# A change to a kernel

A Trainium2 kernel in raw Bass. Each change is traced through the code before it is run; then its result is given, and at the end why.

## The reference

~~~python
import numpy as np
import jax
import jax.numpy as jnp
def _softmax(x, axis=-1):
    return jax.nn.softmax(x, axis=axis)
def _gelu(x):
    return jax.nn.gelu(x, approximate=True)
def _silu(x):
    return jax.nn.silu(x)
def _sigmoid(x):
    return jax.nn.sigmoid(x)
def _layernorm(x, axis=-1, eps=1e-05):
    m = jnp.mean(x, axis=axis, keepdims=True)
    v = jnp.var(x, axis=axis, keepdims=True)
    return (x - m) / jnp.sqrt(v + eps)
def _scatter_add(tgt, idx, src, axis=0):
    return tgt.at[idx].add(src)
def _segment_sum(src, seg, n):
    return jax.ops.segment_sum(src, seg, n)
kernel_name = 'mk_adj_preln_d1_adj_r2_a017d9'
def setup_inputs(seed: int=0):
    np.random.seed(seed)
    _w = jnp.asarray
    def _rec_inputs():
        import jax
        import jax.numpy as jnp
        _gk = jax.random.key(seed)
        x = -0.0002928 + 1 * jax.random.normal(jax.random.fold_in(_gk, 1), (8192, 256), jnp.float32)
        _w = (1.0 + jnp.arange(8192, dtype=jnp.float32)) ** (-0.5)
        _w = _w / _w.mean()
        _pij = jnp.clip(0.000244141 * _w[:, None] * _w[None, :], 0.0, 1.0)
        _a = jax.random.uniform(jax.random.fold_in(_gk, 2), (8192, 8192)) < _pij
        _a = jnp.logical_or(_a, jnp.eye(8192, dtype=bool))
        _af = _a.astype(jnp.float32)
        _af = _af * jax.random.uniform(jax.random.fold_in(_gk, 3), (8192, 8192), jnp.float32, 0.05, 1)
        adj = _af
        return (x, adj)
    x, adj = _rec_inputs()
    def _L0_gnn_setup():
        import jax, jax.numpy as jnp
        import numpy as np
        EPS = 1e-08
        key = jax.random.key(seed)
        k1, k2, k3, k4 = jax.random.split(key, 4)
        N, IN, OUT = (4096, 256, 256)
        x = jax.random.normal(k1, (N, IN), dtype=jnp.float32)
        adj = jax.random.uniform(k2, (N, N), dtype=jnp.float32)
        W = jax.random.normal(k3, (OUT, IN), dtype=jnp.float32) * (1.0 / np.sqrt(IN))
        b = jax.random.normal(k4, (OUT,), dtype=jnp.float32) * 0.01
        return {'x': x, 'adj': adj, 'W': W, 'b': b}
    _L0_gnn_all = _L0_gnn_setup()
    _L0_gnn_in = {k: v for k, v in _L0_gnn_all.items() if k in ('W', 'b')}
    del _L0_gnn_all
    return {'x': x, 'adj': adj, 'L0_gnn_W': _L0_gnn_in['W'], 'L0_gnn_b': _L0_gnn_in['b']}
def reference(x, adj, L0_gnn_W, L0_gnn_b):
    import jax
    import jax.numpy as jnp
    def _L0_gnn_ref(x, adj, W, b):
        import jax, jax.numpy as jnp
        import numpy as np
        EPS = 1e-08
        deg = adj.sum(axis=1)
        dis = (deg + EPS) ** (-0.5)
        a_norm = dis[:, None] * adj * dis[None, :]
        h = a_norm @ x
        return h @ W.T + b
    h = jnp.maximum(_layernorm(x, axis=-1), 0.0)
    x = x + _L0_gnn_ref(h, adj, L0_gnn_W, L0_gnn_b)
    return x
_drawn_inputs = setup_inputs
def setup_inputs(seed=0):
    import zlib
    import numpy as np
    out = dict(_drawn_inputs(seed))
    spreads = {}
    factors = {'L0_gnn_b': 7.393}
    for name, (base, spread) in spreads.items():
        noise = np.random.default_rng([zlib.crc32(name.encode()), seed]).standard_normal(out[name].shape)
        drawn = base * np.exp(spread * noise) if base else spread * noise
        out[name] = jnp.asarray(drawn.astype(out[name].dtype))
    for name, factor in factors.items():
        out[name] = (out[name] * factor).astype(out[name].dtype)
    return out
~~~

## The kernel

This version passes the check below. Parts that the changes do not touch are left out, as marked.

~~~python
from contextlib import ExitStack
import concourse.bass as bass
from concourse import mybir
F32 = mybir.dt.float32
F32R = mybir.dt.float32r
ALU = mybir.AluOpType
ACT = mybir.ActivationFunctionType
AX_X = mybir.AxisListType.X
LN_EPS = 1e-5
DEG_EPS = 1e-8
def gnn_block_kernel(nc, x, adj, W, b, out, part_dram):
    N, FD = x.shape
    T = 128
    B = 32
    Q = T // B
    S = 4
    V = 2
    UC = 1024
    RUN = UC // Q
    M = UC // T
    NC = N // UC
    HC = 2
    G = S * HC
    NQ = N // (S * T)
    QP = NQ // NC
    FH = FD // T
    ONES = 2
    assert QP == 2 and FH == 2 and NC == 8 and M == HC * 4
    L_UNITS = QP * NC * (NC - 1) // 2
    UNITS = L_UNITS + QP * NC * (NC + 1) // 2
    L_TURNS = NQ - QP
    FIRST_M = NC
    D_UNITS = NC + QP * NC * (NC - 1) // 2
    def counted(eng, name, start):
        reg = eng.alloc_register(name)
        eng.reg_mov(reg, start)
        return reg
# ... lines 38 to 42 left out
    with ExitStack() as ctx:
        def sb(name, shape, dt=F32):
            return ctx.enter_context(nc.sbuf_tensor(name, shape, dt))
        def pb(name, shape):
            return ctx.enter_context(nc.psum_tensor(name, shape, F32))
        def sem(name):
            return ctx.enter_context(nc.semaphore(name))
# ... lines 50 to 59 left out
        part = sb("part", [T, S, FD + ONES])
# ... lines 61 to 92 left out
        quad_summed = sem("quad_summed")
        deg_ready = sem("deg_ready")
# ... lines 95 to 106 left out
        nx_scaled = sem("nx_scaled")
        nx_ready = sem("nx_ready")
        hs_hi = sem("hs_hi")
        hs_ready = sem("hs_ready")
        acc_read = sem("acc_read")
        part_stored = sem("part_stored")
        zero_stored = sem("zero_stored")
        tot_loaded = sem("tot_loaded")
        tot_used = sem("tot_used")
        totT_ready = sem("totT_ready")
        fin_ready = sem("fin_ready")
        xb_loaded = sem("xb_loaded")
        xb_ready = sem("xb_ready")
# ... lines 120 to 124 left out
        wT_psum = sem("wT_psum")
        wT_ready = sem("wT_ready")
        ident_ready = sem("ident_ready")
        same_ready = sem("same_ready")
        fills_ready = sem("fills_ready")
        SAME_STEPS = 2 * Q
        FILLS = 6
        block = ctx.enter_context(nc.Block())
        @block.sync
        def _(sp):
            def load_p0(R, c, t, s):
                if t > 0:
                    sp.wait_ge(p0_summed, (t - 1) * S + s + 1)
                sp.dma_start(mt[:, s, :], adj_rows[:, R * S + s, c * UC:(c + 1) * UC]).then_inc(p0_loaded[s], 16)
            def load_m(R, c, u1, v):
                src = [adj_blocks[a, :, bass.ds((R * S + v * V) * Q, V * Q), bass.ds(c, 1), :] for a in range(Q)]
                for a in range(Q):
                    sp.compute_val(src[a].offset * 4)
                if u1 is None:
                    sp.wait_ge(p0_summed, (FIRST_M - 1) * S + (v + 1) * V)
                else:
                    turned = sp.compute_val(u1 * S + (v + 1) * V)
                    sp.wait_ge(tt_ready, turned)
                for a in range(Q):
                    sp.dma_start(mt[a * B:(a + 1) * B, v * V:(v + 1) * V, :].rearrange("i s (b l) -> i (s b) l", b=Q),
                                 src[a].rearrange("i r c l -> i (r c) l")).then_inc(m_loaded[v], 16)
            def load_d(R, c, d1, s):
                src = adj_rows[:, bass.ds(R * S + s, 1), bass.ds(c * UC, UC)]
                sp.compute_val(src.offset * 4)
                if d1 is not None:
                    sp.wait_ge(d_summed, d1 * S + (s + 1))
                sp.dma_start(dt_[:, s:s + 1, :], src).then_inc(d_loaded[s], 16)
            def both(R, i, u1, d1):
                for v in range(S // V):
                    load_m(R, i, u1, v)
                    for s in range(v * V, (v + 1) * V):
                        load_d(R, NC - 1 - i, d1, s)
            u_reg = counted(sp, "sp_u", 0)
            d_reg = counted(sp, "sp_d", NC - 1)
            def loop_both(R, first, end):
                with sp.Fori(first, end) as i:
                    both(R, i, sp.snap(u_reg), sp.snap(d_reg))
                    sp.reg_add(u_reg, u_reg, 1)
                    sp.reg_add(d_reg, d_reg, 1)
            def loop_only_d(R, first, end):
                with sp.Fori(first, end) as i:
                    for s in range(S):
                        load_d(R, NC - 1 - i, sp.snap(d_reg), s)
                    sp.reg_add(d_reg, d_reg, 1)
            def loop_only_m(R, first, end):
                with sp.Fori(first, end) as c:
                    for v in range(S // V):
                        load_m(R, c, sp.snap(u_reg), v)
                    sp.reg_add(u_reg, u_reg, 1)
# ... lines 179 to 183 left out
                        load_p0(R, i, t, s)
            both(QP, 0, None, NC - 1)
            sp.reg_add(d_reg, d_reg, 1)
            loop_only_d(QP, 1, NC - 1)
            loop_both(QP + 1, 0, 1)
            loop_only_d(QP + 1, 1, NC - 1)
            with sp.Fori(2, NC // 2) as P:
                with sp.Fori(0, QP) as h:
                    loop_both(P * QP + h, 0, P)
                    loop_only_d(P * QP + h, P, NC - P)
            with sp.Fori(0, QP) as h:
                loop_both(NC // 2 * QP + h, 0, NC // 2)
            with sp.Fori(NC // 2 + 1, NC) as P:
                with sp.Fori(0, QP) as h:
                    loop_both(P * QP + h, 0, NC - P)
                    loop_only_m(P * QP + h, NC - P, P)
            for v in range(S // V):
                load_m(0, 0, L_UNITS - 1, v)
            sp.reg_mov(u_reg, L_UNITS)
            loop_only_m(0, 1, NC)
            loop_only_m(1, 0, NC)
            with sp.Fori(1, NC) as P:
                with sp.Fori(0, QP) as h:
                    loop_only_m(P * QP + h, P, NC)
        @block.tensor
        def _(pe):
            def products(u, c, k, sums):
                s, half = k // HC, k % HC
                end = 2 * FD + (ONES if sums else 0)
                pe.wait_ge(lo_ready, u * G + (k + 1))
                for j in range(4):
                    tile = bass.ds(c * M + (half * 4 + j), 1)
                    for piece, cols in ((hi, (0, FD)), (hi, (FD, end)), (lo, (FD, end))):
                        last = pe.matmul(acc[s][:, 0:cols[1] - cols[0]], piece[:, k % 4, j * T:(j + 1) * T],
                                         hs[:, tile, cols[0]:cols[1]], start=False, stop=True, skip_group_check=True)
                last.then_inc(pieces_used, 1)
            def clear(turn, s):
                if not (isinstance(turn, int) and turn == 0):
                    pe.wait_ge(acc_read, (turn - 1) * S + (s + 1))
                pe.matmul(acc[s][:, 0:2], zeros[:, :], zeros[:, 0:2], start=True, stop=True, skip_group_check=True)
            def spread(P):
                pe.wait_ge(z_ready, (P + 1) * Q)
                pe.matmul(dis_ps[:, 0:QP * S * Q], same[:, :], z[:, :, :], start=True, stop=True
                          ).then_inc(spread_ready, 1)
            def turn_total(n, s):
                pe.wait_ge(acc_read, (n + L_TURNS) * S + (s + 1))
                for f in range(FH):
                    last = pe.transpose(fin_t[:, f * T:(f + 1) * T], tot[:, s, f * T:(f + 1) * T], ident[:, :])
                last.then_inc(tot_used, 1)
            def times_w(n, s):
                pe.wait_ge(totT_ready, n * S + (s + 1))
                for f in range(FH):
                    last = pe.matmul(fin_o[:, 0:FD], totT[:, f, :], wT[:, f, :], start=(f == 0), stop=(f == FH - 1))
                last.then_inc(fin_ready, 1)
            def unit(u, c, turn=None, finish=None, spreads=None, new_h=False, sums=False):
                if new_h:
                    pe.wait_ge(hs_ready, (c + 1) * M)
                for k in range(G):
                    if turn is not None and k % HC == 0:
                        clear(turn, k // HC)
                    products(u, c, k, sums)
                    if spreads is not None and k == 2:
                        spread(spreads)
                    if finish is not None:
                        if 2 <= k <= 5:
                            times_w(finish, k - 2)
                        if 1 <= k <= 4:
                            turn_total(finish, k - 1)
            pe.wait_ge(ident_ready, 2)
            pe.wait_ge(same_ready, SAME_STEPS)
            pe.wait_ge(fills_ready, FILLS)
            pe.wait_ge(w_loaded, 16)
            for f in range(FH):
                for o in range(FH):
                    last = pe.transpose(fin_t[:, (f * FH + o) * T:(f * FH + o + 1) * T],
                                        w_sb[:, o, f * T:(f + 1) * T], ident[:, :])
            last.then_inc(wT_psum, 1)
            pe.wait_ge(wT_ready, 1)
            spread(0)
            for h in range(QP):
                unit(h, 0, turn=h, new_h=True, sums=True)
            u_reg = counted(pe, "pe_u", QP)
            def next_unit(c, **kw):
                unit(pe.snap(u_reg), c, **kw)
                pe.reg_add(u_reg, u_reg, 1)
            def loop_units(first, end, **kw):
                with pe.Fori(first, end) as c:
                    next_unit(c, **kw)
            with pe.Fori(2, NC) as P:
                for h in range(QP):
                    next_unit(0, turn=P * QP + (h - QP), spreads=P - 1 if h == 0 else None, sums=True)
                    loop_units(1, P, new_h=True, sums=True)
            unit(L_UNITS, 0, turn=L_TURNS, spreads=NC - 1)
            pe.reg_mov(u_reg, L_UNITS + 1)
            loop_units(1, NC, new_h=True)
            next_unit(0, turn=L_TURNS + 1, finish=0)
            loop_units(1, NC)
            with pe.Fori(1, NC - 1) as P:
                for h in range(QP):
                    next_unit(P, turn=P * QP + (h + L_TURNS), finish=P * QP + (h - 1))
                    loop_units(P + 1, NC)
            for h in range(QP):
                R = NQ - QP + h
# ... lines 287 to 291 left out
        def _(act):
            def upper(u, k):
                g = u * G + k
                s, half = k // HC, k % HC
                if half == 0:
                    act.wait_ge(tt_ready, u * S + (s + 1))
                if not (isinstance(u, int) and u == 0 and k < 4):
                    act.wait_ge(pieces_used, g - 3)
                nc.scalar.activation(hi[:, k % 4, :], tt[:, s % 2, half * 4 * T:(half + 1) * 4 * T], ACT.Copy
                                     ).then_inc(hi_ready, 1)
            def sum_d(h, i, d, s):
                act.wait_ge(d_loaded[s], (d + 1) * 16)
                at = bass.ds(s * NC + (NC - 1) - i, 1)
                nc.scalar.activation(dt_[:, s, :], dt_[:, s, :], ACT.Copy, accum_out=dsum[:, h, at]
                                     ).then_inc(d_summed, 1)
            def relu(P):
                act.wait_ge(nx_scaled, (P + 1) * M)
                nc.scalar.activation(nx[:, :, :], nx[:, :, :], ACT.Relu).then_inc(nx_ready, 1)
            def hs_upper(P, m):
                if m == 0:
                    act.wait_ge(disx_ready, (P + 1) * Q)
                    act.wait_ge(nx_ready, P + 1)
                nc.scalar.activation(hs[:, bass.ds(P * M + m, 1), FD:2 * FD], nx[:, m:m + 1, :], ACT.Copy,
                                     scale=disx[:, m:m + 1]).then_inc(hs_hi, 1)
            def copy_total(n, s):
                act.wait_ge(tot_used, n * S + (s + 1))
                nc.scalar.activation(totT[:, :, :], fin_t[:, 0:FD], ACT.Copy).then_inc(totT_ready, 1)
            def scale_rows(n, s):
                act.wait_ge(fin_ready, n * S + (s + 1))
                if s == 0 and not (isinstance(n, int) and n == 0):
                    act.wait_ge(o_ready, n)
                nc.scalar.activation(res[:, s, :], fin_o[:, 0:FD], ACT.Copy, scale=dis[:, bass.ds(n * S + s, 1)]
                                     ).then_inc(res_ready, 1)
            def spill(turn, u, s):
                if s == 0 and not (isinstance(turn, int) and turn == 0):
                    act.wait_ge(part_stored, turn * 16)
                    act.wait_ge(deg_ready, turn)
                act.wait_ge(pieces_used, u * G + HC * (s + 1))
                nc.scalar.activation(part[:, s, :], acc[s][:, 0:FD + ONES], ACT.Copy).then_inc(acc_read, 1)
            READ_AT = [0, 0, 2, 4]
            HS_AFTER = {6: (0, 1, 2), 7: range(3, M)}
            def unit(u, h=None, i=None, d=None, spills=None, finish=None, builds=None, norms=None):
                for k in range(G):
                    if spills is not None:
                        for s in range(S):
                            if READ_AT[s] == k:
                                spill(spills, u - 1, s)
                    upper(u, k)
                    if builds is not None:
                        for m in HS_AFTER.get(k, ()):
                            hs_upper(builds, m)
                    if finish is not None and 3 <= k <= 6:
                        if k > 3:
                            scale_rows(finish, k - 4)
                        copy_total(finish, k - 3)
                    if finish is not None and k == 7:
                        scale_rows(finish, S - 1)
                    if k % HC == HC - 1:
                        s = k // HC
                        if d is not None:
                            sum_d(h, i, d, s)
                if norms is not None:
                    relu(norms)
            u_reg = counted(act, "act_u", QP)
            d_reg = counted(act, "act_d", NC)
            def next_both(h, i, u=None, **kw):
                unit(act.snap(u_reg) if u is None else u, h=h, i=i, d=act.snap(d_reg), **kw)
                if u is None:
                    act.reg_add(u_reg, u_reg, 1)
                act.reg_add(d_reg, d_reg, 1)
            def loop_both(h, first, end):
                with act.Fori(first, end) as i:
                    next_both(h, i)
            def loop_only_d(h, first, end):
                with act.Fori(first, end) as i:
                    for s in range(S):
                        sum_d(h, i, act.snap(d_reg), s)
                    act.reg_add(d_reg, d_reg, 1)
            def loop_only_m(first, end):
                with act.Fori(first, end) as _:
                    unit(act.snap(u_reg))
                    act.reg_add(u_reg, u_reg, 1)
            def sums_free(R):
                act.wait_ge(dsum_clear, R - 1)
            act.wait_ge(fills_ready, FILLS)
            for h in range(QP):
                for i in range(NC // 2):
                    for s in range(S):
                        sum_d(h, i, h * (NC // 2) + i, s)
                if h == 0:
                    relu(0)
                    act.wait_ge(wT_psum, 1)
                    nc.scalar.activation(wT[:, :, :], fin_t[:, :], ACT.Copy).then_inc(wT_ready, 1)
            for m in range(M):
                hs_upper(0, m)
            for h in range(QP):
                sums_free(QP + h)
                next_both(h, 0, u=h, spills=0 if h else None, norms=1 if h == 1 else None)
                loop_only_d(h, 1, NC - 1)
            with act.Fori(2, NC // 2) as P:
                for h in range(QP):
                    sums_free(P * QP + h)
                    next_both(h, 0, spills=P * QP + (h - QP - 1), builds=P - 1 if h == 0 else None, norms=P if h == 1 else None)
                    loop_both(h, 1, P)
                    loop_only_d(h, P, NC - P)
            P = NC // 2
            for h in range(QP):
                sums_free(P * QP + h)
                next_both(h, 0, spills=P * QP + (h - QP - 1), builds=P - 1 if h == 0 else None, norms=P if h == 1 else None)
                loop_both(h, 1, P)
            with act.Fori(NC // 2 + 1, NC - 1) as P:
                for h in range(QP):
                    sums_free(P * QP + h)
                    next_both(h, 0, spills=P * QP + (h - QP - 1), builds=P - 1 if h == 0 else None, norms=P if h == 1 else None)
                    loop_both(h, 1, NC - P)
                    loop_only_m(NC - P, P)
            P = NC - 1
            for h in range(QP):
                sums_free(P * QP + h)
                next_both(h, 0, spills=P * QP + (h - QP - 1), builds=P - 1 if h == 0 else None, norms=P if h == 1 else None)
                loop_only_m(1, P)
            unit(L_UNITS, spills=L_TURNS - 1, builds=NC - 1)
            act.reg_mov(u_reg, L_UNITS + 1)
            def next_unit(**kw):
                unit(act.snap(u_reg), **kw)
                act.reg_add(u_reg, u_reg, 1)
            loop_only_m(1, NC)
            next_unit(finish=0)
            loop_only_m(1, NC)
            with act.Fori(1, NC - 1) as P:
                for h in range(QP):
                    next_unit(finish=P * QP + (h - 1))
                    loop_only_m(P + 1, NC)
            for h in range(QP):
                unit(UNITS - QP + h, finish=NQ - QP + h - 1)
# ... lines 427 to 430 left out
        def _(dve):
            def turn_slot(u, s):
                if s % V == 0:
                    dve.wait_ge(m_loaded[s // V], (u + 1) * (16 * Q))
                nc.vector.transpose(tt[:, s % 2, :].rearrange("p (m b i) -> p b m i", m=M, b=Q),
                                    mt[:, s, :].rearrange("p (b m j) -> p b m j", b=Q, m=M)).then_inc(tt_ready, 1)
            def lower(u, k):
                s, half = k // HC, k % HC
                dve.wait_ge(hi_ready, u * G + (k + 1))
                nc.vector.tensor_tensor(lo[:, k % 4, :], tt[:, s % 2, half * 4 * T:(half + 1) * 4 * T],
                                        hi[:, k % 4, :].bitcast(F32), ALU.subtract).then_inc(lo_ready, 1)
            def add_sums(turn, h):
                dve.wait_ge(acc_read, (turn + 1) * S)
                dve.wait_ge(quad_summed, turn + (QP + 1))
                nc.vector.tensor_tensor(deg[:, h, :], deg[:, h, :], part[:, :, FD], ALU.add).then_inc(deg_ready, 1)
            def full(n, u, s):
                dve.wait_ge(tot_loaded, (n + 1) * 16)
                dve.wait_ge(pieces_used, u * G + HC * (s + 1))
                nc.vector.tensor_tensor(tot[:, s, :], tot[:, s, :], acc[s][:, 0:FD], ALU.add).then_inc(acc_read, 1)
            def quad_sums(P, h, d):
                if not (isinstance(P, int) and P == 0):
                    dve.wait_ge(dege_ready, P)
                dve.wait_ge(d_summed, d * S)
                nc.vector.tensor_reduce(deg[:, h, :], dsum[:, h, :].rearrange("p (s c) -> p s c", c=NC),
                                        AX_X, ALU.add).then_inc(quad_summed, 1)
                dve.wait_ge(quad_summed, P * QP + (h + 1))
                nc.vector.memset(dsum[:, h, :], 0.0).then_inc(dsum_clear, 1)
            def deg_eps(P):
                if isinstance(P, int) and P == 0:
                    dve.wait_ge(quad_summed, QP)
                else:
                    dve.wait_ge(deg_ready, P * QP)
                nc.vector.tensor_scalar(dege[:, :], deg[:, :, :].rearrange("p h s -> p (h s)"), DEG_EPS, None, ALU.add
                                        ).then_inc(dege_ready, 1)
            def fill_z(P):
                if not (isinstance(P, int) and P == 0):
                    dve.wait_ge(spread_ready, P)
                dve.wait_ge(disq_ready, P + 1)
                for b_ in range(Q):
                    p = slice(b_ * B, (b_ + 1) * B)
                    nc.vector.tensor_copy(z[p, b_, :], disq[p, :]).then_inc(z_ready, 1)
                nc.vector.tensor_copy(dis[:, bass.ds(P * (QP * S), QP * S)], disq[:, :]).then_inc(dis_ready, 1)
            def x_stats(P, ms):
                for m in ms:
                    if m == 0:
                        dve.wait_ge(nx_loaded, (P + 1) * (16 * Q))
                    nc.vector.bn_stats(stats[:, m, :], nx[:, m, :]).then_inc(stats_done, 1)
            def x_aggr(P):
                for m in range(M):
                    nc.vector.bn_aggr(mv[:, m, :], stats[:, m, :]).then_inc(mv_done, 1)
            def x_var(P):
                dve.wait_ge(mv_done, (P + 1) * M)
                nc.vector.tensor_scalar(vare[:, :], mv[:, :, 1], LN_EPS, None, ALU.add).then_inc(vare_ready, 1)
            def x_scale(P, ms):
                for m in ms:
                    if m == 0:
                        dve.wait_ge(rstd_ready, P + 1)
                    nc.vector.tensor_scalar(nx[:, m, :], nx[:, m, :], mv[:, m, 0:1], rstd[:, m:m + 1],
                                            ALU.subtract, ALU.mult).then_inc(nx_scaled, 1)
            def place_dis(P):
                dve.wait_ge(spread_ready, P + 1)
                for a in range(Q):
                    p = slice(a * B, (a + 1) * B)
                    nc.vector.tensor_copy(disx[p, :].rearrange("p (r b) -> p r b", b=Q),
                                          dis_ps[p, 0:Q * QP * S].rearrange("p (b r) -> p r b", b=Q)
                                          [:, a * HC:(a + 1) * HC, :]).then_inc(disx_ready, 1)
            def hs_lower(P, ms):
                for m in ms:
                    dve.wait_ge(hs_hi, P * M + (m + 1))
                    tile = bass.ds(P * M + m, 1)
                    nc.vector.scalar_tensor_tensor(out=hs[:, tile, 0:FD], in0=nx[:, m:m + 1, :],
                                                   scalar=disx[:, m:m + 1], in1=hs[:, tile, FD:2 * FD].bitcast(F32),
                                                   op0=ALU.mult, op1=ALU.subtract).then_inc(hs_ready, 1)
            READ_AT = [0, 1, 2, 4]
            HS_AFTER = {6: (0, 1, 2), 7: range(3, M)}
            def unit(u, h=None, spills=None, finish=None, builds=None, norms=None, ends=False):
                for k in range(G):
                    if k in READ_AT:
                        s = READ_AT.index(k)
                        if finish is not None:
                            full(finish, u - 1, s)
                    if norms is not None and k == 2:
                        dve.wait_ge(stats_done, (norms + 1) * M)
                    if spills is not None and k == 4:
                        add_sums(spills, h)
                    if builds is not None:
                        if k == 4:
                            deg_eps(builds)
                        if k == 5:
                            fill_z(builds)
                        if k == 6:
                            place_dis(builds)
                    lower(u, k)
                    if norms is not None and 5 <= k <= 6:
                        x_scale(norms, range((k - 5) * M // 2, (k - 4) * M // 2))
                    if k % HC == 0 and not (ends and k + HC == G):
                        if not (isinstance(u, int) and u == 0 and k == 0):
                            dve.wait_ge(lo_ready, u * G + k)
                        turn_slot(u, k // HC + 1) if k + HC < G else turn_slot(u + 1, 0)
                    if norms is not None:
                        if k < 2:
                            x_stats(norms, range(k * M // 2, (k + 1) * M // 2))
                        if k == 2:
                            x_aggr(norms)
                        if k == 3:
                            x_var(norms)
                    if builds is not None:
                        hs_lower(builds, HS_AFTER.get(k, ()))
            u_reg = counted(dve, "dve_u", QP)
            d_reg = counted(dve, "dve_d", NC + QP * (NC - 1))
            def next_unit(**kw):
                unit(dve.snap(u_reg), **kw)
                dve.reg_add(u_reg, u_reg, 1)
            def loop_units(first, end):
                with dve.Fori(first, end) as _:
                    next_unit()
            dve.wait_ge(fills_ready, FILLS)
            for h in range(QP):
                for i in range(NC // 2):
# ... lines 550 to 562 left out
            deg_eps(0)
            fill_z(0)
            place_dis(0)
            hs_lower(0, range(M))
            turn_slot(0, 0)
            for h in range(QP):
                unit(h, h=0, spills=0 if h else None, norms=1 if h else None)
                quad_sums(1, h, NC + (NC - 1) * (h + 1))
            with dve.Fori(2, NC) as P:
                for h in range(QP):
                    next_unit(h=1 - h, spills=P * QP + (h - QP - 1), builds=P - 1 if h == 0 else None,
                              norms=P if h == 1 else None)
                    loop_units(1, P)
                    with dve.Fori(P, NC) as i:
                        dve.reg_add(d_reg, d_reg, 1)
                    quad_sums(P, h, dve.snap(d_reg))
            unit(L_UNITS, h=1, spills=L_TURNS - 1, builds=NC - 1)
            dve.reg_mov(u_reg, L_UNITS + 1)
            loop_units(1, NC)
            dve.wait_ge(dis_ready, NC)
            next_unit(finish=0)
            loop_units(1, NC)
            with dve.Fori(1, NC - 1) as P:
                for h in range(QP):
                    next_unit(finish=P * QP + (h - 1))
                    loop_units(P + 1, NC)
            for h in range(QP):
                unit(UNITS - QP + h, finish=NQ - QP + h - 1, ends=(h == QP - 1))
# ... lines 591 to 593 left out
        def _(pool):
            def load_nx(P):
                if not (isinstance(P, int) and P == 0):
                    pool.wait_ge(hs_ready, P * M)
                for a in range(Q):
                    pool.dma_start(nx[a * B:(a + 1) * B, :, :],
                                   x_cols[bass.ds(P, 1), a].rearrange("c j m f -> (c j) m f")
                                   ).then_inc(nx_loaded, 16)
            def power_var(P):
                pool.wait_ge(vare_ready, P + 1)
                nc.gpsimd.tensor_tensor(rstd[:, :], vare[:, :], mhalf[:, 0:M], ALU.pow).then_inc(rstd_ready, 1)
            def power_deg(P):
                pool.wait_ge(dege_ready, P + 1)
                nc.gpsimd.tensor_tensor(disq[:, :], dege[:, :], mhalf[:, :], ALU.pow).then_inc(disq_ready, 1)
            def store_part(R):
                pool.wait_ge(acc_read, (R - (QP - 1)) * S)
                pool.dma_start(part_dram[:, bass.ds(R * S, S), :], part[:, :, 0:FD]).then_inc(part_stored, 16)
            def load_tot(n):
                if not (isinstance(n, int) and n == 0):
                    pool.wait_ge(tot_used, n * S)
                pool.dma_start(tot, part_dram[:, bass.ds(n * S, S), :]).then_inc(tot_loaded, 16)
            def load_xb(n, v):
                if not (isinstance(n, int) and n < 2):
                    pool.wait_ge(o_stored, (n - 1) * 16)
                pool.dma_start(xb[v], x_rows[:, bass.ds(n * S, S), :]).then_inc(xb_loaded, 16)
            def add_bias(n, v):
                pool.wait_ge(xb_loaded, (n + 1) * 16)
                bias = b_bc[:, :].rearrange("p (s f) -> p s f", s=1).to_broadcast([T, S, FD])
                nc.gpsimd.tensor_tensor(xb[v], xb[v], bias, ALU.add).then_inc(xb_ready, 1)
            def output(n, v):
                pool.wait_ge(xb_ready, n + 1)
                pool.wait_ge(res_ready, n * S + S)
                nc.gpsimd.tensor_tensor(xb[v], xb[v], res, ALU.add).then_inc(o_ready, 1)
                pool.wait_ge(o_ready, n + 1)
                if isinstance(n, int):
                    rows = n * S
                else:
                    pool.reg_add(out_reg, out_reg, S)
                    rows = pool.snap(out_reg, min_val=S, max_val=(NQ - 2) * S)
                pool.dma_start(out_rows[:, bass.ds(rows, S), :], xb[v]).then_inc(o_stored, 16)
            load_nx(0)
            pool.dma_start(w_sb[:, :, :], W.rearrange("(q p) f -> p q f", p=T)).then_inc(w_loaded, 16)
            pool.dma_start(b_bc[:, :], b.partition_broadcast(T)).then_inc(b_loaded, 16)
            nc.gpsimd.memset(z[:, :, :], 0.0).then_inc(fills_ready, 1)
            nc.gpsimd.memset(hs[:, :, 2 * FD:2 * FD + ONES].bitcast(F32), 1.0).then_inc(fills_ready, 1)
            nc.gpsimd.memset(dsum[:, :, :], 0.0).then_inc(fills_ready, 1)
            nc.gpsimd.memset(mhalf[:, :], -0.5).then_inc(fills_ready, 1)
            nc.gpsimd.memset(zeros[:, :].bitcast(F32), 0.0).then_inc(fills_ready, 1)
            nc.gpsimd.memset(part[:, :, :], 0.0).then_inc(fills_ready, 1)
            nc.gpsimd.memset(ident[:, :], 0.0).then_inc(ident_ready, 1)
            nc.gpsimd.memset(same[:, :], 0.0).then_inc(same_ready, 1)
            pool.wait_ge(ident_ready, 1)
            nc.gpsimd.affine_select(out=ident[:, :], in_=ident[:, :], compare_op=ALU.not_equal, fill=1.0, base=0,
                                    pattern=[[-1, T]], channel_multiplier=1).then_inc(ident_ready, 1)
            for n, off in enumerate(range(-(Q - 1), Q)):
                pool.wait_ge(same_ready, n + 1)
                nc.gpsimd.affine_select(out=same[:, :], in_=same[:, :], compare_op=ALU.not_equal, fill=1.0,
                                        base=off * B, pattern=[[-1, T]], channel_multiplier=1
                                        ).then_inc(same_ready, 1)
            pool.wait_ge(fills_ready, FILLS)
            for R in range(QP):
                pool.dma_start(part_dram[:, R * S:(R + 1) * S, :], part[:, :, 0:FD]).then_inc(zero_stored, 16)
            pool.wait_ge(zero_stored, 16 * QP)
            power_var(0)
            power_deg(0)
            load_nx(1)
            power_var(1)
            store_part(QP)
            with pool.Fori(2, NC) as P:
                power_deg(P - 1)
                store_part(P * QP - 1)
                load_nx(P)
                power_var(P)
                store_part(P * QP)
            power_deg(NC - 1)
            store_part(NQ - 1)
            pool.wait_ge(part_stored, 16 * (NQ - QP))
            pool.wait_ge(b_loaded, 16)
            pool.wait_ge(d_summed, D_UNITS * S)
            load_tot(0)
            load_xb(0, 0)
            add_bias(0, 0)
            load_tot(1)
# ... lines 677 to 686 left out
            output(NQ - 1, 1)
            pool.wait_ge(o_stored, 16 * NQ)
_INS = ["x", "adj", "L0_gnn_W", "L0_gnn_b"]
def kernel(**inputs):
# ... lines 691 to 696 left out
    for name in _INS:
        a = _np.ascontiguousarray(inputs[name])
        arrays[f"in_{name}_dram"] = a
        args.append(nc.dram_tensor(f"in_{name}_dram", a.shape, _mybir.dt.from_np(a.dtype), kind="ExternalInput").ap())
    shape = inputs["x"].shape
    out = nc.dram_tensor("out_0_dram", shape, _mybir.dt.float32, kind="ExternalOutput").ap()
    part = nc.dram_tensor("part_dram", (128, shape[0] // 128, shape[1]), _mybir.dt.float32, kind="Internal").ap()
# ... lines 704 to 707 left out
~~~

## The check

Each version is built for the chip and then run in the instruction-level simulator with its race detector on. The run must end, and the outputs must be finite and agree with the reference within bounds. A version can fail by a data race, a semaphore race, a deadlock, NaN or inf, wrong values, a read of memory that it has not written, or a refusal by the build. The simulator fills memory that was never written with NaN and refuses most reads of bytes that still belong to an earlier tile.

## Change 1, to the kernel above

~~~diff
--- before.py
+++ after.py
@@ -25,10 +25,12 @@
     QP = NQ // NC
     FH = FD // T
     ONES = 2
-    assert QP == 2 and FH == 2 and NC == 8 and M == HC * 4
-    L_UNITS = QP * NC * (NC - 1) // 2
-    UNITS = L_UNITS + QP * NC * (NC + 1) // 2
-    L_TURNS = NQ - QP
+    E = 3
+    L_UNITS = QP * NC * (NC - 1) // 2 + QP * E
+    UNITS = QP * NC * NC
+    L_TURNS = NQ
+    E_TURN = QP * (E - 1)
+    assert QP == 2 and FH == 2 and NC == 8 and M == HC * 4 and NC // 2 == E + 1
     FIRST_M = NC
     D_UNITS = NC + QP * NC * (NC - 1) // 2
     def counted(eng, name, start):
@@ -110,7 +112,6 @@
         hs_ready = sem("hs_ready")
         acc_read = sem("acc_read")
         part_stored = sem("part_stored")
-        zero_stored = sem("zero_stored")
         tot_loaded = sem("tot_loaded")
         tot_used = sem("tot_used")
         totT_ready = sem("totT_ready")
@@ -128,7 +129,7 @@
         same_ready = sem("same_ready")
         fills_ready = sem("fills_ready")
         SAME_STEPS = 2 * Q
-        FILLS = 6
+        FILLS = 5
         block = ctx.enter_context(nc.Block())
         @block.sync
         def _(sp):
@@ -154,9 +155,9 @@
                 if d1 is not None:
                     sp.wait_ge(d_summed, d1 * S + (s + 1))
                 sp.dma_start(dt_[:, s:s + 1, :], src).then_inc(d_loaded[s], 16)
-            def both(R, i, u1, d1):
+            def both(R, i, u1, d1, Rm=None, c=None):
                 for v in range(S // V):
-                    load_m(R, i, u1, v)
+                    load_m(R if Rm is None else Rm, i if c is None else c, u1, v)
                     for s in range(v * V, (v + 1) * V):
                         load_d(R, NC - 1 - i, d1, s)
             u_reg = counted(sp, "sp_u", 0)
@@ -187,10 +188,16 @@
             loop_only_d(QP, 1, NC - 1)
             loop_both(QP + 1, 0, 1)
             loop_only_d(QP + 1, 1, NC - 1)
-            with sp.Fori(2, NC // 2) as P:
-                with sp.Fori(0, QP) as h:
-                    loop_both(P * QP + h, 0, P)
-                    loop_only_d(P * QP + h, P, NC - P)
+            with sp.Fori(0, QP) as h:
+                loop_both(QP * 2 + h, 0, 2)
+                loop_only_d(QP * 2 + h, 2, NC - 2)
+            with sp.Fori(0, QP) as h:
+                loop_both(E * QP + h, 0, E)
+                with sp.Fori(0, NC - 2 * E) as c:
+                    both(E * QP + h, c + E, sp.snap(u_reg), sp.snap(d_reg), Rm=h, c=c)
+                    sp.reg_add(u_reg, u_reg, 1)
+                    sp.reg_add(d_reg, d_reg, 1)
+                loop_only_m(h, NC - 2 * E, E)
             with sp.Fori(0, QP) as h:
                 loop_both(NC // 2 * QP + h, 0, NC // 2)
             with sp.Fori(NC // 2 + 1, NC) as P:
@@ -198,10 +205,10 @@
                     loop_both(P * QP + h, 0, NC - P)
                     loop_only_m(P * QP + h, NC - P, P)
             for v in range(S // V):
-                load_m(0, 0, L_UNITS - 1, v)
+                load_m(0, E, L_UNITS - 1, v)
             sp.reg_mov(u_reg, L_UNITS)
-            loop_only_m(0, 1, NC)
-            loop_only_m(1, 0, NC)
+            loop_only_m(0, E + 1, NC)
+            loop_only_m(1, E, NC)
             with sp.Fori(1, NC) as P:
                 with sp.Fori(0, QP) as h:
                     loop_only_m(P * QP + h, P, NC)
@@ -269,15 +276,23 @@
             def loop_units(first, end, **kw):
                 with pe.Fori(first, end) as c:
                     next_unit(c, **kw)
-            with pe.Fori(2, NC) as P:
+            for h in range(QP):
+                next_unit(0, turn=QP + h, spreads=1 if h == 0 else None, sums=True)
+                next_unit(1, new_h=True, sums=True)
+            for h in range(QP):
+                next_unit(0, turn=E_TURN + 2 * h, spreads=E - 1 if h == 0 else None, sums=True)
+                loop_units(1, E, new_h=True, sums=True)
+                next_unit(0, turn=E_TURN + 2 * h + 1, sums=True)
+                loop_units(1, E, sums=True)
+            with pe.Fori(E + 1, NC) as P:
                 for h in range(QP):
-                    next_unit(0, turn=P * QP + (h - QP), spreads=P - 1 if h == 0 else None, sums=True)
+                    next_unit(0, turn=P * QP + h, spreads=P - 1 if h == 0 else None, sums=True)
                     loop_units(1, P, new_h=True, sums=True)
-            unit(L_UNITS, 0, turn=L_TURNS, spreads=NC - 1)
+            unit(L_UNITS, E, turn=L_TURNS, spreads=NC - 1)
             pe.reg_mov(u_reg, L_UNITS + 1)
-            loop_units(1, NC, new_h=True)
-            next_unit(0, turn=L_TURNS + 1, finish=0)
-            loop_units(1, NC)
+            loop_units(E + 1, NC, new_h=True)
+            next_unit(E, turn=L_TURNS + 1, finish=0)
+            loop_units(E + 1, NC)
             with pe.Fori(1, NC - 1) as P:
                 for h in range(QP):
                     next_unit(P, turn=P * QP + (h + L_TURNS), finish=P * QP + (h - 1))
@@ -322,20 +337,21 @@
                     act.wait_ge(o_ready, n)
                 nc.scalar.activation(res[:, s, :], fin_o[:, 0:FD], ACT.Copy, scale=dis[:, bass.ds(n * S + s, 1)]
                                      ).then_inc(res_ready, 1)
-            def spill(turn, u, s):
+            def spill(turn, u, s, taken):
                 if s == 0 and not (isinstance(turn, int) and turn == 0):
                     act.wait_ge(part_stored, turn * 16)
-                    act.wait_ge(deg_ready, turn)
+                    act.wait_ge(deg_ready, taken)
                 act.wait_ge(pieces_used, u * G + HC * (s + 1))
                 nc.scalar.activation(part[:, s, :], acc[s][:, 0:FD + ONES], ACT.Copy).then_inc(acc_read, 1)
             READ_AT = [0, 0, 2, 4]
             HS_AFTER = {6: (0, 1, 2), 7: range(3, M)}
-            def unit(u, h=None, i=None, d=None, spills=None, finish=None, builds=None, norms=None):
+            def unit(u, h=None, i=None, d=None, spills=None, taken=None, finish=None, builds=None,
+                     norms=None):
                 for k in range(G):
                     if spills is not None:
                         for s in range(S):
                             if READ_AT[s] == k:
-                                spill(spills, u - 1, s)
+                                spill(spills, u - 1, s, spills if taken is None else taken)
                     upper(u, k)
                     if builds is not None:
                         for m in HS_AFTER.get(k, ()):
@@ -373,6 +389,10 @@
                     act.reg_add(u_reg, u_reg, 1)
             def sums_free(R):
                 act.wait_ge(dsum_clear, R - 1)
+            def start_quad(P, h):
+                after_e = isinstance(P, int) and P == E + 1 and h == 0
+                next_both(h, 0, spills=P * QP + (h - 1), taken=P * QP + (h - 1 - QP) + (1 if after_e else 0),
+                          builds=P - 1 if h == 0 else None, norms=P if h == 1 else None)
             act.wait_ge(fills_ready, FILLS)
             for h in range(QP):
                 for i in range(NC // 2):
@@ -388,36 +408,43 @@
                 sums_free(QP + h)
                 next_both(h, 0, u=h, spills=0 if h else None, norms=1 if h == 1 else None)
                 loop_only_d(h, 1, NC - 1)
-            with act.Fori(2, NC // 2) as P:
-                for h in range(QP):
-                    sums_free(P * QP + h)
-                    next_both(h, 0, spills=P * QP + (h - QP - 1), builds=P - 1 if h == 0 else None, norms=P if h == 1 else None)
-                    loop_both(h, 1, P)
-                    loop_only_d(h, P, NC - P)
+            for h in range(QP):
+                sums_free(2 * QP + h)
+                next_both(h, 0, spills=QP + h - 1, builds=1 if h == 0 else None, norms=2 if h == 1 else None)
+                next_both(h, 1)
+                loop_only_d(h, 2, NC - 2)
+            for h in range(QP):
+                sums_free(E * QP + h)
+                next_both(h, 0, spills=E_TURN + 2 * h - 1, taken=E_TURN + h, builds=E - 1 if h == 0 else None,
+                          norms=E if h == 1 else None)
+                loop_both(h, 1, E)
+                next_both(h, E, spills=E_TURN + 2 * h, taken=E_TURN + h)
+                next_both(h, E + 1)
+                loop_only_m(2, E)
             P = NC // 2
             for h in range(QP):
                 sums_free(P * QP + h)
-                next_both(h, 0, spills=P * QP + (h - QP - 1), builds=P - 1 if h == 0 else None, norms=P if h == 1 else None)
+                start_quad(P, h)
                 loop_both(h, 1, P)
             with act.Fori(NC // 2 + 1, NC - 1) as P:
                 for h in range(QP):
                     sums_free(P * QP + h)
-                    next_both(h, 0, spills=P * QP + (h - QP - 1), builds=P - 1 if h == 0 else None, norms=P if h == 1 else None)
+                    start_quad(P, h)
                     loop_both(h, 1, NC - P)
                     loop_only_m(NC - P, P)
             P = NC - 1
             for h in range(QP):
                 sums_free(P * QP + h)
-                next_both(h, 0, spills=P * QP + (h - QP - 1), builds=P - 1 if h == 0 else None, norms=P if h == 1 else None)
+                start_quad(P, h)
                 loop_only_m(1, P)
-            unit(L_UNITS, spills=L_TURNS - 1, builds=NC - 1)
+            unit(L_UNITS, spills=L_TURNS - 1, taken=L_TURNS - 1 - QP, builds=NC - 1)
             act.reg_mov(u_reg, L_UNITS + 1)
             def next_unit(**kw):
                 unit(act.snap(u_reg), **kw)
                 act.reg_add(u_reg, u_reg, 1)
-            loop_only_m(1, NC)
+            loop_only_m(E + 1, NC)
             next_unit(finish=0)
-            loop_only_m(1, NC)
+            loop_only_m(E + 1, NC)
             with act.Fori(1, NC - 1) as P:
                 for h in range(QP):
                     next_unit(finish=P * QP + (h - 1))
@@ -439,9 +466,9 @@
                 dve.wait_ge(hi_ready, u * G + (k + 1))
                 nc.vector.tensor_tensor(lo[:, k % 4, :], tt[:, s % 2, half * 4 * T:(half + 1) * 4 * T],
                                         hi[:, k % 4, :].bitcast(F32), ALU.subtract).then_inc(lo_ready, 1)
-            def add_sums(turn, h):
+            def add_sums(turn, R, h):
                 dve.wait_ge(acc_read, (turn + 1) * S)
-                dve.wait_ge(quad_summed, turn + (QP + 1))
+                dve.wait_ge(quad_summed, R + 1)
                 nc.vector.tensor_tensor(deg[:, h, :], deg[:, h, :], part[:, :, FD], ALU.add).then_inc(deg_ready, 1)
             def full(n, u, s):
                 dve.wait_ge(tot_loaded, (n + 1) * 16)
@@ -503,7 +530,7 @@
                                                    op0=ALU.mult, op1=ALU.subtract).then_inc(hs_ready, 1)
             READ_AT = [0, 1, 2, 4]
             HS_AFTER = {6: (0, 1, 2), 7: range(3, M)}
-            def unit(u, h=None, spills=None, finish=None, builds=None, norms=None, ends=False):
+            def unit(u, h=None, spills=None, R=None, finish=None, builds=None, norms=None, ends=False):
                 for k in range(G):
                     if k in READ_AT:
                         s = READ_AT.index(k)
@@ -512,7 +539,7 @@
                     if norms is not None and k == 2:
                         dve.wait_ge(stats_done, (norms + 1) * M)
                     if spills is not None and k == 4:
-                        add_sums(spills, h)
+                        add_sums(spills, R, h)
                     if builds is not None:
                         if k == 4:
                             deg_eps(builds)
@@ -537,7 +564,7 @@
                     if builds is not None:
                         hs_lower(builds, HS_AFTER.get(k, ()))
             u_reg = counted(dve, "dve_u", QP)
-            d_reg = counted(dve, "dve_d", NC + QP * (NC - 1))
+            d_reg = counted(dve, "dve_d", NC + QP * sum(NC - P for P in range(1, NC // 2 + 1)))
             def next_unit(**kw):
                 unit(dve.snap(u_reg), **kw)
                 dve.reg_add(u_reg, u_reg, 1)
@@ -566,22 +593,42 @@
             hs_lower(0, range(M))
             turn_slot(0, 0)
             for h in range(QP):
-                unit(h, h=0, spills=0 if h else None, norms=1 if h else None)
+                unit(h, h=0, spills=0 if h else None, R=QP, norms=1 if h else None)
                 quad_sums(1, h, NC + (NC - 1) * (h + 1))
-            with dve.Fori(2, NC) as P:
+            for h in range(QP):
+                next_unit(h=1 - h, spills=QP + h - 1, R=2 * QP + h - 1, builds=1 if h == 0 else None,
+                          norms=2 if h == 1 else None)
+                next_unit()
+                quad_sums(2, h, NC + QP * (NC - 1) + (h + 1) * (NC - 2))
+            for h in range(QP):
+                if h == 0:
+                    next_unit(h=1, spills=E_TURN - 1, R=E * QP - 1, builds=E - 1)
+                else:
+                    next_unit(norms=E)
+                loop_units(1, E)
+                next_unit()
+                loop_units(1, E)
+                quad_sums(E, h, NC + QP * (NC - 1 + NC - 2) + (h + 1) * (NC - E))
+                add_sums(E_TURN + 2 * h, E * QP + h, h)
+            first = NC // 2
+            for h in range(QP):
+                next_unit(builds=E) if h == 0 else next_unit(h=0, spills=first * QP, R=first * QP, norms=first)
+                loop_units(1, first)
+                quad_sums(first, h, NC + QP * (NC - 1 + NC - 2 + NC - E) + (h + 1) * (NC - first))
+            with dve.Fori(first + 1, NC) as P:
                 for h in range(QP):
-                    next_unit(h=1 - h, spills=P * QP + (h - QP - 1), builds=P - 1 if h == 0 else None,
+                    next_unit(h=1 - h, spills=P * QP + (h - 1), R=P * QP + (h - 1), builds=P - 1 if h == 0 else None,
                               norms=P if h == 1 else None)
                     loop_units(1, P)
                     with dve.Fori(P, NC) as i:
                         dve.reg_add(d_reg, d_reg, 1)
                     quad_sums(P, h, dve.snap(d_reg))
-            unit(L_UNITS, h=1, spills=L_TURNS - 1, builds=NC - 1)
+            unit(L_UNITS, h=1, spills=L_TURNS - 1, R=NQ - 1, builds=NC - 1)
             dve.reg_mov(u_reg, L_UNITS + 1)
-            loop_units(1, NC)
+            loop_units(E + 1, NC)
             dve.wait_ge(dis_ready, NC)
             next_unit(finish=0)
-            loop_units(1, NC)
+            loop_units(E + 1, NC)
             with dve.Fori(1, NC - 1) as P:
                 for h in range(QP):
                     next_unit(finish=P * QP + (h - 1))
@@ -605,8 +652,8 @@
             def power_deg(P):
                 pool.wait_ge(dege_ready, P + 1)
                 nc.gpsimd.tensor_tensor(disq[:, :], dege[:, :], mhalf[:, :], ALU.pow).then_inc(disq_ready, 1)
-            def store_part(R):
-                pool.wait_ge(acc_read, (R - (QP - 1)) * S)
+            def store_part(turn, R):
+                pool.wait_ge(acc_read, turn * S + S)
                 pool.dma_start(part_dram[:, bass.ds(R * S, S), :], part[:, :, 0:FD]).then_inc(part_stored, 16)
             def load_tot(n):
                 if not (isinstance(n, int) and n == 0):
@@ -639,7 +686,6 @@
             nc.gpsimd.memset(dsum[:, :, :], 0.0).then_inc(fills_ready, 1)
             nc.gpsimd.memset(mhalf[:, :], -0.5).then_inc(fills_ready, 1)
             nc.gpsimd.memset(zeros[:, :].bitcast(F32), 0.0).then_inc(fills_ready, 1)
-            nc.gpsimd.memset(part[:, :, :], 0.0).then_inc(fills_ready, 1)
             nc.gpsimd.memset(ident[:, :], 0.0).then_inc(ident_ready, 1)
             nc.gpsimd.memset(same[:, :], 0.0).then_inc(same_ready, 1)
             pool.wait_ge(ident_ready, 1)
@@ -651,23 +697,37 @@
                                         base=off * B, pattern=[[-1, T]], channel_multiplier=1
                                         ).then_inc(same_ready, 1)
             pool.wait_ge(fills_ready, FILLS)
-            for R in range(QP):
-                pool.dma_start(part_dram[:, R * S:(R + 1) * S, :], part[:, :, 0:FD]).then_inc(zero_stored, 16)
-            pool.wait_ge(zero_stored, 16 * QP)
             power_var(0)
             power_deg(0)
             load_nx(1)
             power_var(1)
-            store_part(QP)
-            with pool.Fori(2, NC) as P:
+            store_part(0, QP)
+            power_deg(1)
+            store_part(1, QP + 1)
+            load_nx(2)
+            power_var(2)
+            store_part(2, QP + 2)
+            power_deg(E - 1)
+            store_part(E_TURN - 1, E * QP - 1)
+            load_nx(E)
+            store_part(E_TURN, E * QP)
+            power_var(E)
+            store_part(E_TURN + 1, 0)
+            store_part(E_TURN + 2, E * QP + 1)
+            power_deg(E)
+            store_part(E_TURN + 3, 1)
+            load_nx(E + 1)
+            power_var(E + 1)
+            store_part(E_TURN + 4, (E + 1) * QP)
+            with pool.Fori(E + 2, NC) as P:
                 power_deg(P - 1)
-                store_part(P * QP - 1)
+                store_part(P * QP - 1, P * QP - 1)
                 load_nx(P)
                 power_var(P)
-                store_part(P * QP)
+                store_part(P * QP, P * QP)
             power_deg(NC - 1)
-            store_part(NQ - 1)
-            pool.wait_ge(part_stored, 16 * (NQ - QP))
+            store_part(NQ - 1, NQ - 1)
+            pool.wait_ge(part_stored, 16 * L_TURNS)
             pool.wait_ge(b_loaded, 16)
             pool.wait_ge(d_summed, D_UNITS * S)
             load_tot(0)
~~~

### Trace

1. The diff, hunk by hunk.
   - Constants: `E = 3`, `L_UNITS`, `UNITS`, `L_TURNS`, `E_TURN`.
   - Semaphores: `zero_stored` goes and `FILLS` becomes 5.
   - SP: `both` gets `Rm` and `c`. Stage 2 and stage E are written out, and the tail starts at chunk E. These touch `mt`, `dt_`, `m_loaded` and `d_loaded`.
   - PE: stages 2 and E are written out, and turns are renumbered. These touch `acc`, `hs` and `acc_read`.
   - ACT: `spill` takes `taken`, a count on `deg_ready`. `start_quad` is new, and stages 2 and E are written out. These touch `part`, `acc` and `dsum`.
   - DVE: `add_sums` takes R, and stages are written out. These touch `deg`, `quad_summed` and `deg_ready`.
   - Pool: the memset of `part` and the zero stores go. `store_part(turn, R)` is listed by hand. These touch `part_dram` and `part_stored`.

2. Constants. N = 8192 gives NC = 8, NQ = 16, QP = 2. `L_UNITS` = 2*28 + 6 = 62. The remaining units are 2*5 for rows 0 and 1 (chunks 3..7) plus 2*(7+6+5+4+3+2+1) = 56. The sum is 62 + 10 + 56 = 128 = `UNITS`. The turns map as 0→row 2, 1→3, 2→4, 3→5, 4→6, 5→0, 6→7, 7→1, 8→8, up to 15→15. That is 16 turns, equal to `L_TURNS`, and `E_TURN` = 4 agrees.

3. SP trips. `loop_only_d(QP, 1, NC - 1)` and the one `both` before it must together cover 7 d chunks, so the end of `Fori` is exclusive. Stage 2: `both` for i = 0, 1, then d for i = 2..5, which gives d chunks 7..2. Stage E: i = 0, 1, 2 gives m chunks 0..2 of row 6+h and d chunks 7, 6, 5. Then c = 0, 1 loads row h, chunks 0, 1, with d chunks 4, 3. Then `loop_only_m(h, 2, 3)` loads chunk 2 of row h. Six m units and five d units per h; ACT consumes `next_both`, two from `loop_both(h, 1, E)`, two more `next_both`, and one `loop_only_m(2, E)`: also six and five. The order matches.

4. PE trips. Stage 2 clears for turns 2 and 3. Stage E clears for 4, 5 (h = 0) and 6, 7 (h = 1), each over chunks 0..2. From P = 4, `turn=P * QP + h` begins at 8. In stage E chunk 2 of `hs` is built at unit entry, and `new_h=True` waits `hs_ready` 3*M before its use. Turn 5 reuses chunks already awaited. The tail starts at c = 3, built in stage 4, and chunk 7 is awaited through `loop_units(E + 1, NC, new_h=True)`. Consistent.

5. Removed zero fill. Do rows 0 and 1 of `part_dram` still get written before `load_tot(0)`? `store_part(E_TURN + 1, 0)` and `store_part(E_TURN + 3, 1)` write them, and `pool.wait_ge(part_stored, 16 * L_TURNS)` = 256 counts 16 stores: turns 0..8 listed (9 of them), loop P = 5..7 with two each is 6, then the last one. That is 16. The fills that remain number five: `z`, `hs`, `dsum`, `mhalf`, `zeros`. `part` is first written by the spill of turn 0 before any read of it.

6. `deg_ready` on the producing side. Only `add_sums` increments it in printed code, and DVE calls it in this order: turn 0 (unit 1), turn 1 and turn 2 (stage 2, `spills=QP + h - 1`), turn 3 (stage E, h = 0, `spills=E_TURN - 1`), turn 4 (`add_sums(E_TURN + 2 * h, ...)`, h = 0), turn 6 (h = 1), turn 8, and so on. Turns 5 and 7 have none, because rows 0 and 1 had their whole degree in the first pass. So the value before turn 3 is spilled is 3.

7. `deg_ready` on the waiting side. Question: does each `taken` equal the number of `add_sums` over earlier turns?
   - Stage 2, no `taken`: spills 1 and 2 wait 1 and 2. Right.
   - Stage E, h = 0, first unit: `spills=E_TURN + 2 * h - 1, taken=E_TURN + h` gives turn 3, taken 4. The number from earlier turns is 3.
   - h = 0, second spill: turn 4, taken 4. Right.
   - h = 1: turn 5, taken 5; turn 6, taken 5. Right, since turn 5 adds none.
   - `start_quad(4, 0)`: turn 7, taken 8 - 3 + 1 = 6. `start_quad(4, 1)`: turn 8, taken 6. P = 5, h = 0: turn 9, taken 7. Right.
   One value stands out: turn 3 waits for 4.

8. Following that value. ACT, in the first unit of stage E (u = 6, k = 0), runs `spill(3, ...)` at s = 0. It waits `part_stored` 48, which the stores of turns 0..2 supply, then `act.wait_ge(deg_ready, 4)`. The fourth increment is the `add_sums(3, 5, 1)` on DVE, at k = 4 of the same unit. Its first line is `dve.wait_ge(acc_read, (turn + 1) * S)` = 16. `acc_read` holds 12 after turns 0, 1 and 2; the next four increments come only from the four spills of turn 3 by ACT (`full` on DVE runs far later). ACT cannot issue them, as it stands at the wait. DVE also cannot reach k = 4 early: `lower` at k = 0 waits `hi_ready`, which ACT's `upper` after the spill would give.

9. Could another increment supply the fourth count? DVE's first-pass lines are left out in part. Yet `deg_eps(1)` waits `deg_ready` 2 for the two rows 2 and 3, and the spills of the passing code waited exactly `turn`. An earlier extra increment would have let `deg_eps` run before row 3's sums were added. The printed counts therefore leave 3 as the maximum.

10. Is a fault met before that point? Stages 1 and 2 keep the older order: `store_part(0, QP)`, `power_deg(1)`, `store_part(1, QP + 1)`, `load_nx(2)`, `power_var(2)`, `store_part(2, QP + 2)`. `power_deg(1)` needs turn 1 spilled, which needs only `part_stored` 16. `quad_sums(2, h, ...)` waits d counts 8 + 14 + 6(h+1) = 28 and 34, matching the loads. `add_sums` for turn 0 waits `quad_summed` 3, which `quad_sums(1, 0)` gives. Nothing breaks there.

11. Weighing. The renumbered turns, chunks and stores fit, but the spill of turn 3 waits for its own successor: ACT holds for `deg_ready` 4, and DVE holds back that increment until turn 3 is spilled. The cycle depends on no timing, so it is met on every schedule at the start of stage E. The forecast is a deadlock, ahead of any comparison of values.

Verdict before the run: it deadlocks (chance of passing: 3 in 100).

### Result

The version deadlocked.

~~~text
DeadlockException: Deadlock detected!
simulate(): machine quiescent with 10 timeline(s) still parked — deadlock:
  Core 0: DVE waits for ACT, ACT waits for DVE.
  The program has branches, so an instruction said to be still to come may never run.
  Core 0: DVE is stuck at I-10700 (TensorTensor, kernel.py:467): hi_ready (Sem111) is 48 and must be >= 49. ACT I-7440 (Activation, kernel.py:315) would add 1, but comes 6 instructions after I-13350, where ACT is stuck; 271 more instructions would add to it.
  Core 0: ACT is stuck at I-13350 (FusedRegOps, just before kernel.py:345): deg_ready (Sem117) is 3 and must be >= 4. DVE I-10724 (TensorTensor, kernel.py:472) would add 1, but comes 11 instructions after I-10700, where DVE is stuck; 6 more instructions would add to it.
  Core 0: PL is stuck at I-12746 (TensorTensor, kernel.py:654): dege_ready (Sem121) is 2 and must be >= 3. DVE I-10726 (TensorScalarPtr, kernel.py:490) would add 1, but comes 12 instructions after I-10700, where DVE is stuck; 3 more instructions would add to it.
  Core 0: PE is stuck at I-2284 (Matmult, kernel.py:230): acc_read (Sem134) is 12 and must be >= 13. ACT I-7425 (Activation, kernel.py:345)
~~~

## Trying a fix

Steps 7 and 8 found this fault. ACT is stuck just before kernel.py:345 with deg_ready 3 where `taken=E_TURN + h` asks 4; DVE is stuck with hi_ready 48, below 49. The repair asks 3 at h = 0 and keeps 5 at h = 1.

~~~diff
--- before.py
+++ after.py
@@ -416,5 +416,5 @@
             for h in range(QP):
                 sums_free(E * QP + h)
-                next_both(h, 0, spills=E_TURN + 2 * h - 1, taken=E_TURN + h, builds=E - 1 if h == 0 else None,
+                next_both(h, 0, spills=E_TURN + 2 * h - 1, taken=E_TURN + 2 * h - 1, builds=E - 1 if h == 0 else None,
                           norms=E if h == 1 else None)
                 loop_both(h, 1, E)
~~~

The new count is 3 for turn 3 and 5 for turn 5, which are the calls of `add_sums` before each. The other spills already match: turns 4 and 6 ask 4 and 5, turns 7 and 8 ask 6, the last asks 13. `deg_eps` finds 4, 6 and 8, and the order of Pool's stores follows the spills. What remains is a fault in stage E or in the tail that the deadlock hid; the recount shows none. Chance of passing: 90 in 100.

The patched version passed the check.

The run confirms that the patched counts can be met and that the values and the race detector accept stage E and the tail; the patched version was not run on a chip. The patch cures the fault: turn 3 still waits for the three earlier reads of the sums in `part`, and turn 5 keeps its 5. It gives up no overlap or part of the change, and the printed lines show no other place to mend.

## Why change 1 failed

The rule comes from the code and the message: a wait must not need an increment that comes behind it. Before the change every turn had its `add_sums`, so `act.wait_ge(deg_ready, turn)` asked for the earlier turns alone. A chip would be expected to hang as well: the Trainium skill's page on debugging hangs lists unsatisfiable semaphore waits as a cause.

The trace in hindsight. The forecast was right, and by the true cause. Step 7 decided it ("turn 3, taken 4. The number from earlier turns is 3"), and step 8 followed the cycle to the wait that the run reported.

One small slip is in step 10: "needs only `part_stored` 16". The spill of turn 1 also waits `deg_ready` 1 and, per slot, `pieces_used` 10, 12, 14 and 16; all of these can be met. Step 4 is loose too: chunk 2 of `hs` is built at k = 6 and 7 of the first unit of stage E, not at its entry, and the `hs_ready` wait covers that.

Step 9 rested in part on left-out DVE lines; the message settles it. The passing of the patched version supports the turn, chunk and store counts of steps 2 to 5.

To carry over. When turns are renumbered and some turns no longer raise a semaphore, recount for each wait the increments that can come before it, the first trip of each new stage included.
